# A change to a kernel

A Trainium2 kernel in Tile for eight cores. Each change is traced through the code before it is run; then its result is given, and at the end why.

## The inputs

From the reference program:

~~~python
kernel_name = 'mk_macaron_d2_jaxref_r8_f95d7f'
~~~

The reference program's inputs, by name, type and shape, before any split over the cores:

~~~text
L0_attn_x: bfloat16 [32, 256, 128]
L0_attn_Wq: bfloat16 [128, 128]
L0_attn_bq: bfloat16 [128]
L0_attn_Wd: bfloat16 [128, 32]
L0_attn_bd: bfloat16 [32]
L0_attn_Wu: bfloat16 [32, 256]
L0_attn_bu: bfloat16 [256]
L0_attn_Wo: bfloat16 [128, 128]
L0_attn_bo: bfloat16 [128]
L0_ffn_weight: bfloat16 [128, 128]
L0_ffn_aux_weight1: bfloat16 [128, 128]
L0_ffn_aux_weight2: bfloat16 [128, 128]
L0_ffn_bias: bfloat16 [128]
L1_attn_Q: bfloat16 [64, 128, 16]
L1_attn_K: bfloat16 [64, 128, 16]
L1_attn_V: bfloat16 [64, 128, 16]
L1_attn_W: bfloat16 [128, 64, 16]
L1_ffn_w_freq_real: bfloat16 [128, 128]
L1_ffn_w_freq_imag: bfloat16 [128, 128]
L1_ffn_bias: bfloat16 [128]
~~~

## The kernel

This version passes the check below.

~~~python
import numpy as np
import concourse.bass as bass
from concourse import mybir
AF = mybir.ActivationFunctionType
OP = mybir.AluOpType
BF = mybir.dt.bfloat16
F32 = mybir.dt.float32
I32 = mybir.dt.int32
PSUM = bass.MemoryType.PSUM
NB, H = 4, 16
GROUPS = [list(range(8))]
def input_shard_spec():
    return {"L0_attn_x": (("core_a", "core_b", "hbm"), None, None)}
def _consts():
    import ml_dtypes
    bf = ml_dtypes.bfloat16
    n = np.arange(128)
    ang = 2.0 * np.pi * ((n[:, None] * n[None, :]) % 128) / 128.0
    c, s = np.cos(ang), np.sin(ang)
    ident = np.eye(128)
    center = ident - 1.0 / 128.0
    onesk = np.full((128, 128), 1.0 / 128.0)
    cc, scn = c @ center, s @ center
    blk = (n[:, None] // 8 == n[None, :] // 8).astype(np.float64)
    blk16 = blk[:, ::8]
    arr = np.concatenate([ident, center, onesk, 0.5 * ident, blk, blk16, c, s, cc, scn, scn, -cc], axis=1)
    return arr.astype(np.float32).astype(bf)
class K:
    pass
def kernel(tc, ins, outs):
    nc = tc.nc
    k = K()
    out = outs[0]
    cdram = nc.inline_tensor(_consts(), name="consts")
    nc.scalar.preload_act_table_set("exp_and_others")
    with (
        tc.tile_pool(name="w", bufs=1) as wp,
        tc.tile_pool(name="act", bufs=4) as ap_,
        tc.tile_pool(name="wk", bufs=2) as wk,
        tc.tile_pool(name="pt", bufs=6) as ptp,
        tc.tile_pool(name="ps", bufs=2, space=PSUM) as ps,
    ):
        xin = ins["L0_attn_x"][:, :, :].rearrange("b (t p) d -> p (b t) d", p=128)
        x0 = wp.tile([128, 2 * NB, 128], BF, name="x0")
        nc.sync.dma_start(out=x0[:, 0:4], in_=xin[:, 0:4])
        cst = wp.tile([128, 11 * 128 + 16], BF, name="cst")
        nc.scalar.dma_start(out=cst[:, 0:656], in_=cdram[:, 0:656])
        nc.sync.dma_start(out=x0[:, 4:8], in_=xin[:, 4:8])
        ident, center, onesk, half_i, blk = (cst[:, i * 128 : (i + 1) * 128] for i in range(5))
        blkall = cst[:, 512:656]
        C, S = cst[:, 656:784], cst[:, 784:912]
        cs, sc = cst[:, 912:1168], cst[:, 1168:1424]
        def load(name, shape, src, eng):
            t = wp.tile(shape, BF, name=name)
            eng.dma_start(out=t[:], in_=src)
            return t
        def col(name, n, eng):
            return load(name + "_c", [n, 1], ins[name][:].unsqueeze(1), eng)
        def bcast(name, n, eng):
            return load(name + "_b", [128, n], ins[name][:].unsqueeze(0).to_broadcast([128, n]), eng)
        w1 = load("w1", [128, 128], ins["L0_ffn_weight"][:, :], nc.scalar)
        w2 = load("w2", [128, 128], ins["L0_ffn_aux_weight1"][:, :], nc.scalar)
        w3 = load("w3", [128, 128], ins["L0_ffn_aux_weight2"][:, :], nc.sync)
        bf_c = col("L0_ffn_bias", 128, nc.gpsimd)
        wq = load("wq", [128, 128], ins["L0_attn_Wq"][:, :], nc.sync)
        wd = load("wd", [128, 32], ins["L0_attn_Wd"][:, :], nc.scalar)
        wu = load("wu", [32, 256], ins["L0_attn_Wu"][:, :], nc.sync)
        bq_c = col("L0_attn_bq", 128, nc.gpsimd)
        bd_c = col("L0_attn_bd", 32, nc.gpsimd)
        bu = bcast("L0_attn_bu", 256, nc.gpsimd)
        wo = load("wo", [128, 128], ins["L0_attn_Wo"][:, :], nc.sync)
        bo_c = col("L0_attn_bo", 128, nc.gpsimd)
        nc.scalar.dma_start(out=cst[:, 656:1424], in_=cdram[:, 656:1424])
        wr = load("wr", [128, 128], ins["L1_ffn_w_freq_real"][:, :], nc.sync)
        wi = load("wi", [128, 128], ins["L1_ffn_w_freq_imag"][:, :], nc.sync)
        b1_c = col("L1_ffn_bias", 128, nc.gpsimd)
        b_1 = bcast("L1_ffn_bias", 128, nc.gpsimd)
        qk = wp.tile([128, 2048], BF, name="qk")
        nc.sync.dma_start(out=qk[0:64, :], in_=ins["L1_attn_Q"][:, :, :].rearrange("q d h -> q (d h)"))
        nc.sync.dma_start(out=qk[64:128, :], in_=ins["L1_attn_K"][:, :, :].rearrange("q d h -> q (d h)"))
        v2 = wp.tile([128, 2048], BF, name="v2")
        vflat = ins["L1_attn_V"][:, :, :].rearrange("q d h -> q (d h)")
        nc.sync.dma_start(out=v2[0:64, :], in_=vflat)
        nc.sync.dma_start(out=v2[64:128, 0:2047], in_=vflat[:, 1:2048])
        nc.gpsimd.memset(v2[64:128, 2047:2048], 0.0)
        wt = load("wt", [128, 1024], ins["L1_attn_W"][:, :, :].rearrange("d v h -> d (v h)"), nc.sync)
        BANK = 2048
        where = {"S": (0, 2, 2), "mm": (4, 3, 1), "t": (7, 1, 1), "w": (6, 2, 1), "q": (4, 2, 1)}
        for i in range(NB):
            where[f"c{i}"] = (i, 1, 1)
        def mmtile(name, shape=(128, 512), dt=F32, tag="mm"):
            bank0, bufs, banks = where[tag]
            t = ps.tile(
                [128, banks * BANK // (4 if dt == F32 else 2)], dt, name=name, tag=tag, offset=bank0 * BANK, bufs=bufs
            )
            if len(shape) == 2:
                return t[:, 0 : shape[1]]
            if len(shape) == 3:
                return t[:, 0 : shape[1] * shape[2]].rearrange("p (a b) -> p a b", b=shape[2])
            return t[:, 0 : shape[1] * shape[2] * shape[3]].rearrange(
                "p (a b c) -> p a b c", b=shape[2], c=shape[3]
            )
        def sb(name, shape, dt=BF):
            return wp.tile(shape, dt, name=name)
        def f32col(name, src, mul=1.0):
            t = sb(name, [128, 1], F32)
            nc.vector.tensor_scalar(t[:], src[:], mul, None, op0=OP.mult)
            return t
        def prep_ffn():
            p = mmtile("p_t", (128, 128), BF, "w")
            nc.tensor.transpose(p[:], w2[:], ident)
            w2T = sb("w2T", [128, 128])
            nc.vector.tensor_copy(w2T[:], p[:])
            pc = mmtile("p_w1T", tag="w")
            nc.tensor.matmul(pc[:, 0:128], lhsT=w1[:], rhs=center, start=True, stop=True)
            w1T = sb("w1T", [128, 128])
            nc.scalar.copy(w1T[:], pc[:, 0:128])
            p2 = mmtile("p_w23", tag="w")
            nc.tensor.matmul(p2[:, 0:128], lhsT=w2T[:], rhs=w3[:], start=True, stop=True)
            w23 = sb("w23", [128, 128])
            nc.vector.tensor_copy(w23[:], p2[:, 0:128])
            p3 = mmtile("p_w123", tag="w")
            nc.tensor.matmul(p3[:, 0:128], lhsT=w1T[:], rhs=w23[:], start=True, stop=True)
            k.wf = sb("wf", [128, 128])
            nc.vector.tensor_copy(k.wf[:], p3[:, 0:128])
            k.bf = f32col("bf", bf_c)
        def prep_attn0():
            p = mmtile("p_wdT", tag="w")
            nc.tensor.matmul(p[0:32, 0:128], lhsT=wd[:], rhs=center, start=True, stop=True)
            wdT = sb("wdT", [32, 128])
            nc.vector.tensor_copy(wdT[:], p[0:32, 0:128])
            bdb = sb("bdb", [32, 128])
            nc.vector.tensor_copy(bdb[:], bd_c[:].to_broadcast([32, 128]))
            p2 = mmtile("p_wdu", tag="w")
            nc.tensor.matmul(p2[:, 0:256], lhsT=wdT[:], rhs=wu[:], start=True, stop=True)
            nc.tensor.matmul(p2[:, 256:512], lhsT=bdb[:], rhs=wu[:], start=True, stop=True)
            k.wkv = sb("wkv", [128, 2, 16, 8])
            k.bkv = sb("bkv", [128, 2, 16, 8])
            nc.vector.tensor_copy(k.wkv[:], p2[:, 0:256].rearrange("p (h two e) -> p two h e", two=2, e=8))
            nc.vector.tensor_tensor(
                k.bkv[:].rearrange("p two h e -> p h two e"),
                p2[:, 256:512].rearrange("p (h two e) -> p h two e", two=2, e=8),
                bu[:].rearrange("p (h two e) -> p h two e", two=2, e=8),
                op=OP.add,
            )
            p3 = mmtile("p_wq", tag="w")
            nc.tensor.matmul(p3[:, 0:128], lhsT=center, rhs=wq[:], start=True, stop=True)
            k.wqc = sb("wqc", [128, 128])
            nc.scalar.copy(k.wqc[:], p3[:, 0:128])
            k.wo2 = sb("wo2", [128, 128])
            nc.vector.tensor_scalar(k.wo2[:], wo[:], 2.0, None, op0=OP.mult)
            k.bo2 = f32col("bo2", bo_c, 2.0)
            k.bq = f32col("bq", bq_c)
        def prep_fft():
            p = mmtile("p_ab", tag="w")
            nc.tensor.matmul(p[:, 0:256], lhsT=wr[:], rhs=cs, start=True, stop=False)
            nc.tensor.matmul(p[:, 0:256], lhsT=wi[:], rhs=sc, start=False, stop=True)
            ab = sb("ab", [128, 256])
            nc.scalar.copy(ab[:], p[:, 0:256])
            p2 = mmtile("p_m", tag="w")
            nc.tensor.matmul(p2[:, 0:128], lhsT=ab[:, 0:128], rhs=C, start=True, stop=False)
            nc.tensor.matmul(p2[:, 0:128], lhsT=ab[:, 128:256], rhs=S, start=False, stop=True)
            k.m1 = sb("m1", [128, 128])
            nc.vector.tensor_scalar(k.m1[:], p2[:, 0:128], 1.0 / 128.0, None, op0=OP.mult)
            k.m2 = sb("m2", [128, 128])
            nc.vector.tensor_scalar(k.m2[:], k.m1[:], 0.5, None, op0=OP.mult)
            k.b2 = sb("b2", [128, 128])
            nc.vector.tensor_scalar(k.b2[:], b_1[:], 0.5, None, op0=OP.mult)
            k.b1 = f32col("b1", b1_c)
        def prep_attn1():
            k.wqT = sb("wqT", [128, 16, 64])
            k.wkT = sb("wkT", [128, 16, 64])
            k.wvT = sb("wvT", [128, 1024])
            k.wp = sb("wpT", [128, 8, 128])
            wt2 = sb("wt2", [128, 16, 64])
            for g in range(4):
                hs = slice(4 * g, 4 * g + 4)
                nc.scalar.copy(wt2[:, hs, :], wt[:].rearrange("p (v h) -> p h v", h=16)[:, hs, :])
                yield
            qkv = qk[:].rearrange("p (d h) -> p d h", h=16)
            for g in range(2):
                p = mmtile(f"p_qk{g}", (128, 1024), BF, "w")
                for i in range(8):
                    nc.tensor.transpose(p[:, i * 128 : (i + 1) * 128], qkv[:, :, g * 8 + i], ident)
                pv = p[:].rearrange("p (i two e) -> p two i e", i=8, two=2)
                nc.vector.tensor_copy(k.wqT[:, g * 8 : g * 8 + 8, :], pv[:, 0])
                nc.vector.tensor_copy(k.wkT[:, g * 8 : g * 8 + 8, :], pv[:, 1])
                yield
            v2v = v2[:].rearrange("p (d h) -> p d h", h=16)
            p = mmtile("p_v", (128, 1024), BF, "w")
            for j in range(8):
                nc.tensor.transpose(p[:, j * 128 : (j + 1) * 128], v2v[:, :, 2 * j], ident)
            nc.vector.tensor_copy(k.wvT[:], p[:])
            yield
            p = mmtile("p_w", (128, 1024), BF, "w")
            for j in range(8):
                nc.tensor.transpose(
                    p[:, j * 128 : (j + 1) * 128], wt2[:, 2 * j : 2 * j + 2, :].rearrange("p a e -> p (a e)"), ident
                )
            nc.vector.tensor_scalar(
                k.wp[:], p[:].rearrange("p (j d) -> p j d", j=8), 0.125, None, op0=OP.mult
            )
            yield
        def newx(nm="X"):
            return ap_.tile([128, 256], BF, name=nm, bufs=2)
        def bank(name, tag, dt=F32):
            return mmtile(name, (128, 512), dt, tag)
        def norm(X, tag, exact=False):
            p = bank("p_n", tag)
            nc.tensor.matmul(p[:, 0:256], lhsT=center, rhs=X, start=True, stop=True)
            sq = wk.tile([128, 256], BF, name=f"sq_{tag}")
            nc.scalar.activation(sq[:], p[:, 0:256], AF.Square)
            if exact:
                xc = wk.tile([128, 256], BF, name=f"xc_{tag}")
                nc.scalar.copy(xc[:], p[:, 0:256])
                X = xc[:]
            yield
            for t in range(2):
                nc.tensor.matmul(
                    p[:, 256 + t : 257 + t], lhsT=sq[:, t * 128 : (t + 1) * 128], rhs=onesk[:, 0:1],
                    start=True, stop=True,
                )
            ve = wk.tile([128, 2], F32, name=f"ve_{tag}")
            nc.vector.tensor_scalar(ve[:], p[:, 256:258], 4e-5, None, op0=OP.add)
            rs = wk.tile([128, 2], BF, name=f"rs_{tag}")
            nc.gpsimd.tensor_tensor(rs[:], ve[:], k.mhalf[:], op=OP.pow)
            yield
            for t in range(2):
                nc.tensor.matmul(
                    p[:, 256 + t * 128 : 384 + t * 128], lhsT=rs[:, t : t + 1].to_broadcast([128, 128]), rhs=ident,
                    start=True, stop=True,
                )
            xn = ap_.tile([128, 256], BF, name=f"xn3_{tag}", bufs=1) if exact else wk.tile([128, 256], BF, name=f"xn_{tag}")
            nc.vector.tensor_tensor(xn[:], X, p[:, 256:512], op=OP.mult)
            yield
            return xn
        def ffn0(X, tag):
            xn = yield from norm(X[:], tag)
            p = bank("p_f", tag)
            k.at_ffn = nc.tensor.matmul(p[:, 0:256], lhsT=k.wf[:], rhs=xn[:], start=True, stop=True).ins
            s = wk.tile([128, 256], BF, name=f"s_{tag}")
            nc.scalar.activation(s[:], p[:, 0:256], AF.Tanh, bias=k.bf[:])
            xo = newx(f"X_{tag}")
            nc.vector.tensor_tensor(xo[:], s[:], X[:], op=OP.add)
            yield
            return xo
        def ffn1(X, tag):
            xn = yield from norm(X[:], tag)
            p = bank("p_f", tag)
            nc.tensor.matmul(p[:, 0:256], lhsT=k.m1[:], rhs=xn[:], start=True, stop=True)
            xo = newx(f"X3_{tag}")
            nc.vector.scalar_tensor_tensor(xo[:], p[:, 0:256], k.b1[:], X[:], op0=OP.add, op1=OP.add)
            yield
            return xo
        def attn0(X, tag):
            xn = yield from norm(X[:], tag)
            pk = bank("pk", tag)
            pkv = pk.rearrange("p (t two e) -> p t two e", t=2, two=2)
            for t in range(2):
                o = pk[:, t * 256 : (t + 1) * 256]
                nc.tensor.matmul(o, lhsT=onesk, rhs=k.bkv[:].rearrange("p a h e -> p (a h e)"), start=True, stop=False)
                nc.tensor.matmul(
                    o, lhsT=xn[:, t * 128 : (t + 1) * 128],
                    rhs=k.wkv[:].rearrange("p a h e -> p (a h e)"), start=False, stop=True,
                )
            ke = wk.tile([128, 2, 128], BF, name=f"ke_{tag}")
            nc.scalar.activation(ke[:], pkv[:, :, 0, :], AF.Exp)
            kr = wk.tile([128, 2, 128], BF, name=f"kr_{tag}")
            nc.scalar.activation(kr[:], pkv[:, :, 0, :], AF.Relu)
            va = wk.tile([128, 2, 144], BF, name=f"va_{tag}")
            nc.gpsimd.memset(va[:, :, 128:144], 1.0)
            nc.scalar.copy(va[:, :, 0:128], pkv[:, :, 1, :])
            kf = wk.tile([128, 2, 128], BF, name=f"kf_{tag}")
            nc.vector.scalar_tensor_tensor(kf[:], ke[:], 1.0, kr[:], op0=OP.min, op1=OP.add)
            yield
            pq = bank("pq", "q")
            k.at_q = nc.tensor.matmul(pq[:, 0:256], lhsT=k.wqc[:], rhs=xn[:], start=True, stop=True).ins
            qe = wk.tile([128, 256], BF, name=f"qe_{tag}")
            nc.scalar.activation(qe[:], pq[:, 0:256], AF.Exp, bias=k.bq[:])
            qr = wk.tile([128, 256], BF, name=f"qr_{tag}")
            nc.scalar.activation(qr[:], pq[:, 0:256], AF.Relu, bias=k.bq[:])
            qf = wk.tile([128, 256], BF, name=f"qf_{tag}")
            nc.vector.scalar_tensor_tensor(qf[:], qe[:], 1.0, qr[:], op0=OP.min, op1=OP.add)
            yield
            pc = bank("pc", tag)
            for t in range(2):
                nc.tensor.matmul(pc[:, 0:144], lhsT=kf[:, t], rhs=va[:, t], start=(t == 0), stop=(t == 1))
            ctx = wk.tile([128, 144], BF, name=f"ctx_{tag}")
            nc.vector.tensor_tensor(ctx[:], pc[:, 0:144], blkall, op=OP.mult)
            yield
            po = bank("po", tag)
            for t in range(2):
                nc.tensor.matmul(
                    po[:, t * 256 : t * 256 + 144], lhsT=qf[:, t * 128 : (t + 1) * 128], rhs=ctx[:], start=True, stop=True
                )
            pov = po.rearrange("p (t e) -> p t e", t=2)
            rd = wk.tile([128, 2, 16], F32, name=f"rd_{tag}")
            nc.vector.tensor_scalar(rd[:], pov[:, :, 128:144], 1e-6, None, op0=OP.add)
            rd2 = wk.tile([128, 2, 16], F32, name=f"rd2_{tag}")
            nc.vector.reciprocal(rd2[:], rd[:])
            at = wk.tile([128, 2, 16, 8], BF, name=f"at_{tag}")
            nc.vector.tensor_tensor(
                at[:], pov[:, :, 0:128].rearrange("p t (h e) -> p t h e", e=8),
                rd2[:].unsqueeze(3).to_broadcast([128, 2, 16, 8]), op=OP.mult,
            )
            yield
            pt = bank("p_at", tag, BF)
            for t in range(2):
                nc.tensor.transpose(
                    pt[:, t * 128 : (t + 1) * 128], at[:, t].rearrange("p h e -> p (h e)"), ident
                )
            atT = wk.tile([128, 256], BF, name=f"atT_{tag}")
            nc.scalar.copy(atT[:], pt[:, 0:256])
            yield
            p = bank("p_o", tag)
            nc.tensor.matmul(p[:, 0:256], lhsT=k.wo2[:], rhs=atT[:], start=True, stop=True)
            xo = newx(f"X_{tag}")
            nc.vector.scalar_tensor_tensor(xo[:], p[:, 0:256], k.bo2[:], X[:], op0=OP.add, op1=OP.add)
            yield
            return xo
        def pre(b, tag):
            pT = bank("pT0", tag, BF)
            for t in range(2):
                nc.tensor.transpose(pT[:, t * 128 : (t + 1) * 128], x0[:, 2 * b + t], ident)
            X = newx(f"X_{tag}")
            nc.vector.tensor_scalar(X[:], pT[:, 0:256], 2.0, None, op0=OP.mult)
            yield
            X = yield from ffn0(X, tag)
            X = yield from attn0(X, tag)
            X = yield from ffn0(X, tag)
            X = yield from ffn1(X, tag)
            k.X3[b] = X
            k.xn3[b] = yield from norm(X[:], tag, exact=True)
        okc = wp.tile([128, NB], F32, name="okc")
        k.X3, k.xn3 = {}, {}
        def cols(d, b):
            return d[b][:]
        def proj(b):
            xT = cols(k.xn3, b)
            qT = ap_.tile([128, 8, 256], BF, name="qT", bufs=2)
            kT = ap_.tile([128, 8, 256], BF, name="kT", bufs=2)
            va = ap_.tile([128, 2, 16, 65], BF, name="vaug", bufs=3)
            k.qkv[b] = (qT, kT, va)
            nc.gpsimd.memset(va[:, :, :, 64:65], 1.0)
            for jj in range(4):
                for w, dst in ((k.wqT, qT), (k.wkT, kT)):
                    p = mmtile("p_qkp", tag="mm")
                    for i in range(2):
                        j = jj * 2 + i
                        nc.tensor.matmul(
                            p[:, i * 256 : (i + 1) * 256],
                            lhsT=w[:, 2 * j : 2 * j + 2, :].rearrange("p a e -> p (a e)"),
                            rhs=xT, start=True, stop=True,
                        )
                    o = dst[:, jj * 2 : jj * 2 + 2, :]
                    pi = p[:].rearrange("p (i n) -> p i n", i=2)
                    if w is k.wkT:
                        nc.scalar.copy(o, pi)
                    else:
                        nc.vector.tensor_copy(o, pi)
                    yield
                if jj < 2:
                    for t in range(2):
                        p = mmtile("p_vp", tag="mm")
                        nc.tensor.matmul(
                            p[:], lhsT=xT[:, t * 128 : (t + 1) * 128], rhs=k.wvT[:, jj * 512 : (jj + 1) * 512],
                            start=True, stop=True,
                        )
                        o = va[:, t, jj * 8 : jj * 8 + 8, 0:64]
                        pi = p[:].rearrange("p (h e) -> p h e", h=8)
                        if t == 0:
                            nc.scalar.copy(o, pi)
                        else:
                            nc.vector.tensor_copy(o, pi)
                        yield
        def yT_part(yT, yn, jj):
            pT = mmtile("p_yT", (128, 2, 256), BF, "mm")
            for i in range(2):
                for t in range(2):
                    j = jj * 2 + i
                    nc.tensor.transpose(
                        pT[:, i, t * 128 : (t + 1) * 128],
                        yn[:, t, 2 * j : 2 * j + 2, :].rearrange("p a e -> p (a e)"), ident,
                    )
            nc.vector.tensor_copy(yT[:, jj * 2 : jj * 2 + 2, :], pT[:])
        def zproj(b, yT):
            p = mmtile("p_z", tag="mm")
            for j in range(8):
                nc.tensor.matmul(
                    p[:, 0:256], lhsT=k.wp[:, j, :], rhs=yT[:, j, :], start=(j == 0), stop=(j == 7)
                )
            xo = ap_.tile([128, 256], BF, name="X4", bufs=4)
            nc.vector.tensor_tensor(xo[:], p[:, 0:256], cols(k.X3, b), op=OP.add)
            return xo
        def scores(b, j):
            qT, kT, va = k.qkv[b]
            pS = mmtile("pS", (128, 2, 512), tag="S")
            for kt in range(2):
                for a in range(2):
                    r = slice(64 * a, 64 * a + 64)
                    o = pS[:, a, 0:256] if kt == 0 else pS[:, a, 256:384]
                    nc.tensor.matmul(
                        o, lhsT=kT[r, j, kt * 128 : (kt + 1) * 128], rhs=qT[r, j, kt * 128 : 256],
                        start=True, stop=True,
                    )
            pt = ptp.tile([128, 2, 384], BF, name="pt")
            nc.scalar.activation(pt[:], pS[:, :, 0:384], AF.Exp, scale=1.0 / 128.0)
            dv = pt[:].rearrange("p a (g e) -> p a g e", e=128)[:, :, 0:3:2, :]
            nc.gpsimd.affine_select(
                dv, dv, pattern=[[0, 2], [0, 2], [1, 128]], compare_op=OP.is_ge, fill=0.0, base=0,
                channel_multiplier=-1,
            )
            k.pt[b, j] = pt
        def values(b, j):
            qT, kT, va = k.qkv[b]
            if j == 0:
                k.yn[b] = ap_.tile([128, 2, 16, 64], BF, name="yn", bufs=2)
                k.yT[b] = ap_.tile([128, 8, 256], BF, name="yT", bufs=2)
                k.rzb[b] = ap_.tile([128, 8, 2, 2], F32, name="rzb", bufs=2)
            pt = k.pt.pop((b, j))
            py = mmtile("py", (128, 2, 2, 65))
            for a in range(2):
                h = 2 * j + a
                nc.tensor.matmul(py[:, 0, a, :], lhsT=pt[:, a, 0:128], rhs=va[:, 0, h, :], start=True, stop=True)
                nc.tensor.matmul(py[:, 1, a, :], lhsT=pt[:, a, 128:256], rhs=va[:, 0, h, :], start=True, stop=False)
                nc.tensor.matmul(py[:, 1, a, :], lhsT=pt[:, a, 256:384], rhs=va[:, 1, h, :], start=False, stop=True)
            nc.vector.reciprocal(k.rzb[b][:, j], py[:, :, :, 64])
            nc.vector.tensor_tensor(
                k.yn[b][:, :, 2 * j : 2 * j + 2, :], py[:, :, :, 0:64],
                k.rzb[b][:, j].unsqueeze(3).to_broadcast([128, 2, 2, 64]), op=OP.mult,
            )
        def check(b):
            rzf = k.rzb[b][:].rearrange("p j t a -> p (j t a)")
            le = wk.tile([128, 32], F32, name="le")
            nc.vector.tensor_scalar(le[:], rzf, 1e30, None, op0=OP.is_le)
            le2 = wk.tile([128, 32], F32, name="le2")
            nc.vector.scalar_tensor_tensor(
                le2[:], rzf, 1e-30, le[:], op0=OP.is_ge, op1=OP.mult, accum_out=okc[:, b : b + 1]
            )
        def attn1_truemax(b):
            qT, kT, va = k.qkv[b]
            yn = ap_.tile([128, 2, 16, 64], BF, name="yn", bufs=2)
            yT = ap_.tile([128, 8, 256], BF, name="yT", bufs=2)
            for h in range(H):
                j, r = h // 2, slice(64 * (h % 2), 64 * (h % 2) + 64)
                for t in range(2):
                    n = 128 * (t + 1)
                    p = mmtile("p_s")
                    nc.tensor.matmul(
                        p[:, 0:n], lhsT=qT[r, j, t * 128 : (t + 1) * 128], rhs=kT[r, j, 0:n], start=True, stop=True
                    )
                    sm = wk.tile([128, 256], F32, name="sm")
                    nc.vector.tensor_tensor(sm[:, 0:n], p[:, 0:n], causal[:, 256 - n : 256], op=OP.add)
                    mx = wk.tile([128, 1], F32, name="mx")
                    nc.vector.reduce_max(mx[:], sm[:, 0:n], axis=mybir.AxisListType.X)
                    nm = wk.tile([128, 1], F32, name="nm")
                    nc.vector.tensor_scalar(nm[:], mx[:], -1.0 / 128.0, None, op0=OP.mult)
                    e = wk.tile([128, 256], BF, name="es")
                    z = wk.tile([128, 1], F32, name="z")
                    nc.scalar.activation(e[:, 0:n], sm[:, 0:n], AF.Exp, scale=1.0 / 128.0, bias=nm[:], accum_out=z[:])
                    rz = wk.tile([128, 1], F32, name="rzs")
                    nc.vector.reciprocal(rz[:], z[:])
                    pT = mmtile("p_eT", (128, 256), BF)
                    for c in range(t + 1):
                        nc.tensor.transpose(pT[:, c * 128 : (c + 1) * 128], e[:, c * 128 : (c + 1) * 128], ident)
                    eT = wk.tile([128, 256], BF, name="eT")
                    nc.vector.tensor_copy(eT[:, 0:n], pT[:, 0:n])
                    py = mmtile("py_s", tag="mm")
                    for c in range(t + 1):
                        nc.tensor.matmul(
                            py[:, 0:64], lhsT=eT[:, c * 128 : (c + 1) * 128], rhs=va[:, c, h, 0:64],
                            start=(c == 0), stop=(c == t),
                        )
                    nc.vector.tensor_scalar(yn[:, t, h, :], py[:, 0:64], rz[:], None, op0=OP.mult)
            for jj in range(4):
                yT_part(yT, yn, jj)
            k.x4[b] = zproj(b, yT)
        ov = out[:, :, :].rearrange("(r b) (p t) d -> b p r (t d)", b=NB, t=2)
        evs = [wp.tile([128, 8, 258], BF, name=f"ev{b}") for b in range(NB)]
        def tail(b):
            x4 = k.x4[b]
            xn = yield from norm(x4[:], "t")
            p = mmtile("p_out", tag="t")
            xnv = xn[:].rearrange("p (c t) -> p t c", t=2)
            x4v = x4[:].rearrange("p (c t) -> p t c", t=2)
            for t in range(2):
                o = p[:, t * 128 : (t + 1) * 128]
                nc.tensor.matmul(o, lhsT=onesk, rhs=k.b2[:], start=True, stop=False)
                nc.tensor.matmul(o, lhsT=x4v[:, t], rhs=half_i, start=False, stop=False)
                nc.tensor.matmul(o, lhsT=xnv[:, t], rhs=k.m2[:], start=False, stop=True)
            ob = wk.tile([128, 258], BF, name="ob")
            nc.vector.tensor_copy(ob[:, 0:256], p[:, 0:256])
            nc.vector.tensor_copy(ob[:, 256:258].bitcast(F32), okc[:, b : b + 1])
            yield
            ev = evs[b]
            with tc.collective(replica_groups=GROUPS, shared_outs=[ev[:]], sems=1) as cc:
                (recv,) = cc.sems
                inc = cc.remote_dma_broadcast_einops(
                    ev[:], ob[:], remote_sem=recv, repeat="R p f -> S p R f"
                )
                cc.wait_inc(recv, inc, acquire=[ev[:]])
            nc.sync.dma_start(out=ov[b][:, 0:4], in_=ev[:, 0:4, 0:256])
            nc.scalar.dma_start(out=ov[b][:, 4:8], in_=ev[:, 4:8, 0:256])
            yield
        k.qkv, k.x4, k.pt, k.yn, k.yT, k.rzb = {}, {}, {}, {}, {}, {}
        k.mhalf = sb("mhalf", [128, 2], F32)
        nc.gpsimd.memset(k.mhalf[:], -0.5)
        def run(*gens):
            gens = list(gens)
            while gens:
                gens = [g for g in gens if next(g, 1) is None]
        def attention():
            LAG, N = 3, 8 * NB
            projs = [proj(b) for b in range(NB)]
            tails = []
            s = 0
            while s < N + LAG + 3 or tails:
                if s < N:
                    scores(s // 8, s % 8)
                    if s // 8 + 1 < NB:
                        for _ in range(1 + s % 2):
                            next(projs[s // 8 + 1], None)
                v = s - LAG
                if 0 <= v < N:
                    values(v // 8, v % 8)
                v = s - LAG - 1
                if 0 <= v < N and v % 2 == 1:
                    yT_part(k.yT[v // 8], k.yn[v // 8], v % 8 // 2)
                tails = [g for g in tails if next(g, 1) is None]
                v = s - LAG - 2
                if 0 <= v < N and v % 8 == 7:
                    check(v // 8)
                    k.x4[v // 8] = zproj(v // 8, k.yT[v // 8])
                    tails.append(tail(v // 8))
                s += 1
        prep_ffn()
        pres = [pre(b, f"c{b}") for b in range(NB)]
        def ticks(m, *others):
            for _ in range(m):
                for i, g in enumerate(pres):
                    if k.tick >= i:
                        next(g, None)
                for g in others:
                    next(g, None)
                k.tick += 1
        k.tick = 0
        prep1 = prep_attn1()
        with tc.manual_schedule(engines={mybir.EngineType.PE}):
            ticks(1)
            prep_ffn()
            ticks(5)
            prep_attn0()
            ticks(6)
            prep_fft()
            ticks(30, prep1)
            run(prep1)
            run(proj(0))
        with tc.manual_schedule(engines={mybir.EngineType.PE}):
            attention()
        okall = wp.tile([128, NB * 8], F32, name="okall")
        for b in range(NB):
            nc.vector.tensor_copy(okall[:, b * 8 : b * 8 + 8].unsqueeze(2), evs[b][:, :, 256:258].bitcast(F32))
        oks = wp.tile([128, 1], F32, name="oks")
        nc.vector.reduce_sum(oks[:], okall[:], axis=mybir.AxisListType.X)
        ones = wp.tile([128, 128], F32, name="ones")
        nc.gpsimd.memset(ones[:], 1.0)
        pf = mmtile("pf")
        nc.tensor.matmul(pf[:, 0:1], lhsT=ones[:], rhs=oks[:], start=True, stop=True)
        flag = wp.tile([128, 1], I32, name="flag")
        nc.vector.tensor_scalar(flag[:], pf[:, 0:1], 128.0 * 128.0 * 8.0 - 0.5, None, op0=OP.is_lt)
        fv = nc.values_load(flag[0:1, 0:1], min_val=0, max_val=1)
        with tc.If(fv > 0, preferred_fallthrough_block=False):
            causal = wp.tile([128, 256], F32, name="causal")
            nc.gpsimd.memset(causal[:], 0.0)
            nc.gpsimd.affine_select(
                causal[:, 128:256], causal[:, 128:256], pattern=[[-1, 128]], compare_op=OP.is_ge, fill=-1e30, base=0,
                channel_multiplier=1,
            )
            for b in range(NB):
                run(proj(b))
                attn1_truemax(b)
                run(tail(b))
~~~

## The check

Each version is built for the chip and then run in the instruction-level simulator with its race detector on. The run must end, and the outputs must be finite and agree with the reference within bounds. A version can fail by a data race, a semaphore race, a deadlock, NaN or inf, wrong values, a read of memory that it has not written, or a refusal by the build. The simulator fills memory that was never written with NaN and refuses most reads of bytes that still belong to an earlier tile. Tile gives a tile its slot at its first write; tiles of one tag take their slots in the order in which the code first writes them, while other ready work may be reordered; a deadlock over slots is found when the kernel is built. The race detector takes semaphore waits and drains, with what follows from them, as order. Queue order serves between TensorE's matmuls and transposes, except in the row-tile case below; on another engine it does not order a compute instruction's write after an earlier compute instruction's read, whatever the distance. It also counts as data races, when nothing orders them, two engines on one PSUM bank and 32-partition quadrant, reads included; two matmuls from different row tiles of one tiling mode into one bank and quadrant; and two Pool instructions in which different Q7 cores both read or both write the same 16 partitions, the cores being counted from each operand's start partition. A wait on an engine's compute instruction covers its earlier compute instructions. Most reads of SBUF or PSUM bytes last written under another tensor's name are refused, padding included.

## Change 1, to the kernel above

~~~diff
--- before.py
+++ after.py
@@ -540,10 +540,14 @@
                 for i, g in enumerate(pres):
                     if k.tick >= i:
                         next(g, None)
+                    if i == 0 and 0 in k.xn3:
+                        next(proj0, None)
+                        next(proj0, None)
                 for g in others:
                     next(g, None)
                 k.tick += 1
         k.tick = 0
+        proj0 = proj(0)
         prep1 = prep_attn1()
         with tc.manual_schedule(engines={mybir.EngineType.PE}):
             ticks(1)
@@ -552,9 +556,9 @@
             prep_attn0()
             ticks(6)
             prep_fft()
-            ticks(30, prep1)
-            run(prep1)
-            run(proj(0))
+            while len(k.xn3) < NB:
+                ticks(1, prep1)
+            run(prep1, proj0)
         with tc.manual_schedule(engines={mybir.EngineType.PE}):
             attention()
         okall = wp.tile([128, NB * 8], F32, name="okall")
~~~

### Trace

1. The diff has three parts.
   - In `ticks`, after stream 0's `next`, two `next(proj0, None)` calls run once `0 in k.xn3`. These touch tag `mm` (banks 4, 5, 6), tiles `qT`, `kT`, `vaug`, and reads of `xn3_c0`, `k.wqT`, `k.wkT`, `k.wvT`.
   - `proj0 = proj(0)` is added before `prep1`.
   - `ticks(30, prep1)`, `run(prep1)`, `run(proj(0))` become a `while len(k.xn3) < NB` loop of single ticks, then `run(prep1, proj0)`.

2. Are the names bound? `ticks` closes over `proj0`, which is assigned before the first call `ticks(1)`. `proj` is a generator, so its body, including `k.qkv[b] = ...`, runs only at the first `next`. By then `k.qkv` is `{}` from the earlier line, and `k.xn3` was set by `k.X3, k.xn3 = {}, {}`. Bound.

3. When does `0 in k.xn3` become true? The yields of `pre` are: 1 at the start, `ffn0` 3+1, `attn0` 3+6, `ffn0` 4, `ffn1` 4, `norm` 3, which is 25. Call 26 returns from `norm` and stores `k.xn3[b]`. Stream i gets its first call at tick i, so stream 0 stores at tick 25, and streams 1, 2, 3 at 26, 27, 28.

4. Are the projection weights emitted by tick 25? Ticks 0 to 11 come from `ticks(1)`, `ticks(5)`, `ticks(6)`. `prep1` is advanced from tick 12. It yields 4 + 2 + 1 + 1 = 8 times, at ticks 12 to 19, and ends at tick 20. `k.wqT`, `k.wkT`, `k.wvT` are all written by tick 18 in code order, before the first read at tick 25. Tile then supplies the waits on those tensors.

5. Does the loop end, and is the work complete? Ticks 12 to 28 run, 17 trips. After tick 28 the dictionary has four entries. `ticks(30, ...)` formerly reached tick 41, but ticks 29 to 41 had only exhausted generators. At 25, 26, 27, 28 `proj0` takes 2 steps each, 8 in all. `proj` yields 4 + 4 + 2 + 2 = 12. The eight cover jj=0 and jj=1 with all four V pieces; `run` drives the last four and the end. In `run`, finished `prep1` returns 1 and is dropped, while `proj0` keeps returning None until its end. All of `qT`, `kT`, `vaug` is emitted before `attention()`, which advances only `projs[1]` and later.

6. Do the `mm` banks meet live tiles? `mm` is banks 4–6, `q` is 4–5, `w` is 6–7. Stream i emits `pq` at its call 10, tick 9+i, the last at tick 12. The last `w` tile, `p_w`, is at tick 19. Both precede tick 25, so every `mm` tile still follows them in code. During ticks 25–28 the remaining streams use `c1`, `c2`, `c3`, banks 1 to 3, disjoint from 4–6. Stream 0 has nothing left on bank 0. No new bank sharing arises, so no new collision between engines on a bank arises either. The handling of overlapping tags is not printed, yet the relative order of overlapping tiles is unchanged.

7. Could the PE order deadlock, being fixed by `manual_schedule`? The first trips: `p_qkp` q takes one bank, k the next, V t=0 the third, V t=1 needs one of them released, for example by the `tensor_copy` into `qT`. That copy needs only the earlier matmuls. Every later reuse likewise waits on an evacuation that stands earlier in code. Streams 1–3's matmuls behind `proj0` depend on nothing in `proj0` except queue position. No cycle is formed.

8. Are SBUF lifetimes altered? `xn3_c0` has `bufs=1` but only one tile of that tag is ever made, because later streams have tags `c1` to `c3`. Batch 0 is first of `qT`, `kT` (2 slots) and `vaug` (3 slots), as formerly. `X3_c0` stays held for `zproj`. No tile is added, so space does not grow.

9. Neighbours on other engines: `proj0`'s evacuations on ScalarE and VectorE now mix with norm work of streams 1–3, on different tensors. The Pool `memset(va[:, :, :, 64:65], 1.0)` starts at partition 0, like the other full-height Pool work near it, so each core keeps to its own 16 partitions. Operands are the same as before.

10. The change moves existing instructions earlier and drops empty ticks. The riskiest access is the first `mm` write at tick 25 into a bank formerly `q`; it closes because the last `pq` is emitted at tick 12. The forecast is a pass.

Verdict before the run: it passes the check (chance of passing: 94 in 100).

### Result

The version passed the check.

## Why change 1 passed

A near version read memory that it had not written, or went out of bounds:

~~~text
concourse.bass_interp.WorkerFailure: Worker process crashed during simulation: 1 (exit code 1), 2 (exit code 1), 3 (exit code 1), 4 (exit code 1), 5 (exit code 1), 6 (exit code 1), 7 (exit code 1), 8 (exit code 1)
Worker 1 raised RuntimeError: Attempt to read data for sbuf tensor wqT_523 (id: 138) accessed memory that's uninitialized
(The other workers' errors are in this exception's `raised`, and on stderr.)
~~~

From that version to this one:

~~~diff
--- before.py
+++ after.py
@@ -557,6 +557,6 @@
             ticks(6)
             prep_fft()
-            ticks(4, prep1)
-            ticks(13)
+            while len(k.xn3) < NB:
+                ticks(1, prep1)
             run(prep1, proj0)
         with tc.manual_schedule(engines={mybir.EngineType.PE}):
~~~

The weak point is that `proj0` starts inside `ticks`, so its matmuls read `k.wqT`, `k.wkT` and `k.wvT` while the preparation loop is still running. These tiles are written only by `prep1`, and a read is served only by writes that stand before it in the traced code.

`while len(k.xn3) < NB: ticks(1, prep1)` advances `prep1` on every tick from 12. Four `wt2` copies fill ticks 12 to 15, `wqT` and `wkT` are complete at tick 17, and `wvT` at 18. `0 in k.xn3` first holds at tick 25.

The near version ran the same 17 ticks, as `ticks(4, prep1)` and `ticks(13)`. Its `prep1` therefore stopped after the four `wt2` copies, and `proj0` began at tick 25 with `wqT` unwritten. The transposes and copies that fill it came only in `run(prep1, proj0)`. That is what the message says: reading `wqT_523` "accessed memory that's uninitialized".

The order comes from the code and the fault from the message. On a chip the matmul would take whatever SBUF held; that was not run.

The trace in hindsight. The forecast was right. Step 4 decided it: it counted `prep1`'s yields from tick 12 and placed all three weight tiles by tick 18, ahead of the first read at tick 25, which is the distance the near version lost. Recounted: 25 yields in `pre`, 17 trips, 8 plus 4 yields in `proj`, and the last `pq` at tick 12 all hold. Step 6 rested on left-out handling of overlapping tags ("is not printed"). The pass settles in the simulator its doubt about banks 4 to 6, and at the build step 7's question of a deadlock.

To carry over. When a generator is started earlier inside an interleaved schedule, count the ticks at which each tile it reads is written by the other generators, and check that those generators are still being advanced before its first step.
